# A change to a kernel

A Trainium2 kernel in Tile for eight cores. Each change is traced through the code before it is run; then its result is given, and at the end why.

## The inputs

From the reference program:

~~~python
kernel_name = 'mk_seq_preln_d2_jaxref_r8_8dbafa'
~~~

The reference program's inputs, by name, type and shape, before any split over the cores:

~~~text
L0_attn_hidden_states: bfloat16 [16, 512, 128]
L0_attn_w_attn: bfloat16 [384, 128]
L0_attn_b_attn: bfloat16 [384]
L0_attn_w_proj: bfloat16 [128, 128]
L0_attn_b_proj: bfloat16 [128]
L0_ffn_Wg: bfloat16 [128, 8]
L0_ffn_bg: bfloat16 [8]
L0_ffn_W1: bfloat16 [8, 128, 512]
L0_ffn_b1: bfloat16 [8, 512]
L0_ffn_W2: bfloat16 [8, 512, 128]
L0_ffn_b2: bfloat16 [8, 128]
L1_attn_w_Q: bfloat16 [128, 128]
L1_attn_w_K: bfloat16 [128, 128]
L1_attn_w_V: bfloat16 [128, 128]
L1_ffn_w_gate: bfloat16 [352, 128]
L1_ffn_w_up: bfloat16 [352, 128]
L1_ffn_w_down: bfloat16 [128, 352]
~~~

## The kernel

This version passes the check below.

~~~python
import ml_dtypes
import numpy as np
import concourse.bass as bass
from concourse import mybir
BF = mybir.dt.bfloat16
F32 = mybir.dt.float32
FR = mybir.dt.float32r
H16 = mybir.dt.float16
I32 = mybir.dt.int32
ALU = mybir.AluOpType
ACT = mybir.ActivationFunctionType
AX = mybir.AxisListType
NSEQ = 2
T = 512
E = 128
H = 16
NE = 8
FF = 512
IW = 352
EPS = 1e-5
SC = float(8 ** -0.5)
TIE = 1.0 + 2.0 ** -22
MAGIC = 1.5 * 2.0 ** 22
L1SHIFT = 3.0
DVE_NS = {"tensor_scalar": 0.6, "tensor_tensor": 1.05, "tensor_copy": 0.9, "scalar_tensor_tensor": 1.05,
          "tensor_reduce": 1.05, "reciprocal": 6.4, "bn_stats": 22.0, "bn_aggr": 5.0, "max": 5.0}
POOL_NS = {"tensor_tensor": 2.3, "tensor_scalar": 10.0, "affine_select": 1.0}
UNIT_US = (0.87, 0.87, 1.1, 1.1, 0.93, 0.93)
LIM0 = 8.0 * 76.0 ** 2
LIM1 = 8.0 * 14.0 ** 2
LIM1_MEAN = 8.0 * 3.2 ** 2
WARM0, WARM1, WARM2, WARM3 = 5, 6, 1, 2
class Costed:
    def __init__(self, eng, now, chain, ns_col, fixed):
        self.eng, self.now, self.chain, self.ns_col, self.fixed, self.t = eng, now, chain, ns_col, fixed, 0.0
    def __getattr__(self, name):
        f = getattr(self.eng, name)
        if self.ns_col and name not in self.ns_col:
            return f
        def call(*a, **k):
            cost = self.fixed
            if self.ns_col:
                ap = a[1] if name == "tensor_reduce" else a[0] if a else k["out"]
                n = float(np.prod(ap.shape[1:]))
                cost += 1e-3 * (160.0 if k.get("op") == ALU.pow else self.ns_col[name]) * n
                self.t = max(self.t, self.now[0]) + cost
            self.chain[0] = max(self.chain[0] + cost + 0.13, self.t, self.now[0] + cost)
            return f(*a, **k)
        return call
def input_shard_spec():
    return {"L0_attn_hidden_states": (("core_a", "core_b", "hbm"), None, None)}
def kernel(tc, ins, outs):
    nc = tc.nc
    out = outs[0]
    S, SP, now, chain = nc.scalar, nc.sync, [0.0], [0.0]
    V, G = Costed(nc.vector, now, chain, DVE_NS, 0.065), Costed(nc.gpsimd, now, chain, POOL_NS, 0.1)
    PE = Costed(nc.tensor, now, chain, None, 0.6)
    ident_np = np.eye(128, dtype=np.float32)
    hm_np = np.zeros((128, 12), np.float32)
    for p in range(128):
        hm_np[p, (p // 8) % 8] = 1.0
        hm_np[p, 8 + (p // 8) % 4] = 1.0
    const_np = np.concatenate([ident_np, hm_np, np.full((128, 4), -0.5, np.float32), np.full((128, 1), -L1SHIFT, np.float32)], axis=1)
    sel_np = np.zeros((128, 3, 128), np.float32)
    for p in range(128):
        for k in range(3):
            sel_np[p, k, 32 * k + p // 8] = 1.0
    const_d = nc.inline_tensor(const_np)
    sel_d = nc.inline_tensor(sel_np.reshape(128, 384).astype(ml_dtypes.bfloat16))
    zero_d = nc.inline_tensor(np.zeros((1, NE * FF // 2), np.float32))
    from contextlib import ExitStack
    with ExitStack() as st:
        cp = st.enter_context(tc.sbuf_pool(name="const", bufs=1))
        wk = st.enter_context(tc.sbuf_pool(name="work", bufs=2))
        pt_pool = st.enter_context(tc.sbuf_pool(name="pt", bufs=4))
        ps_sc = st.enter_context(tc.psum_pool(name="ps_sc", bufs=2))
        ps_o = st.enter_context(tc.psum_pool(name="ps_o", bufs=2))
        ps_m = st.enter_context(tc.psum_pool(name="ps_m", bufs=2))
        st.enter_context(tc.manual_schedule(engines={mybir.EngineType.PE, mybir.EngineType.Activation, mybir.EngineType.Pool}))
        def ct(shape, dt, name):
            return cp.tile(shape, dt, name=name)
        va0 = ct([128, 4, 2, 1088], FR, "va0")
        for kb in range(4):
            eng = (V, G, G, G)[kb]
            eng.memset(va0[:, kb].bitcast(F32), 0.0)
            vk = va0[:, kb].rearrange("p g (h x) -> p g h x", x=136)
            eng.memset(vk[:, 0, :, 64:72].bitcast(F32), 1.0)
            eng.memset(vk[:, 1, :, 0:8].bitcast(F32), 1.0)
        xin = ct([128, NSEQ, 4, E], BF, "xin")
        xd = ins["L0_attn_hidden_states"]
        SP.dma_start(out=xin[:, 0], in_=xd[0].rearrange("(n p) e -> p n e", p=128))
        cst = ct([128, 145], F32, "cst")
        S.dma_start(out=cst[:], in_=const_d[:])
        wa = ct([128, 3, E], BF, "wa")
        S.dma_start(out=wa[:], in_=ins["L0_attn_w_attn"].rearrange("(c p) e -> p c e", p=128))
        wp = ct([128, E], BF, "wp")
        for b in range(2):
            SP.dma_start(out=wp[:, 64 * b:64 * b + 64].rearrange("p (a c) -> p a c", a=2),
                         in_=ins["L0_attn_w_proj"].rearrange("p (a b c) -> p b a c", a=2, b=2)[:, b])
        ba = ct([128, 3], BF, "ba")
        SP.dma_start(out=ba[:], in_=ins["L0_attn_b_attn"].rearrange("(c p) -> p c", p=128))
        bvp = ct([128, 1], BF, "bvp")
        for a in range(2):
            for b in range(2):
                o = 256 + 64 * a + 32 * b
                SP.dma_start(out=bvp[64 * b + 32 * a:64 * b + 32 * a + 32, :],
                             in_=ins["L0_attn_b_attn"][o:o + 32].rearrange("(p o) -> p o", o=1))
        bpb = ct([128, E], BF, "bpb")
        SP.dma_start(out=bpb[:], in_=ins["L0_attn_b_proj"].rearrange("(o e) -> o e", o=1).broadcast_to([128, E]))
        SP.dma_start(out=xin[:, 1], in_=xd[1].rearrange("(n p) e -> p n e", p=128))
        wg = ct([128, NE], BF, "wg")
        SP.dma_start(out=wg[0:127], in_=ins["L0_ffn_Wg"][0:127, :])
        SP.dma_start(out=wg[127:128], in_=ins["L0_ffn_bg"].rearrange("(o x) -> o x", o=1))
        wgr = ct([128, NE], BF, "wgr")
        G.memset(wgr[96:128], 0.0)
        SP.dma_start(out=wgr[0:127], in_=ins["L0_ffn_Wg"][127:128, :].broadcast_to([127, NE]))
        wraw = ct([128, 2 * NE * FF], BF, "wraw")
        w1, w1r = (wraw[:, NE * FF * i:NE * FF * (i + 1)].rearrange("p (x f) -> p x f", x=NE) for i in range(2))
        SP.dma_start(out=w1[0:127], in_=ins["L0_ffn_W1"][:, 0:127, :].rearrange("x d f -> d x f"))
        SP.dma_start(out=w1[127:128], in_=ins["L0_ffn_b1"].rearrange("(o x) f -> o x f", o=1))
        SP.dma_start(out=w1r[127:128].rearrange("p x f -> p (x f)").bitcast(F32), in_=zero_d[:])
        SP.dma_start(out=w1r[0:127], in_=ins["L0_ffn_W1"][:, 127:128, :].rearrange("x d f -> d x f").broadcast_to([127, NE, FF]))
        w2 = ct([128, NE, 4, E], BF, "w2")
        for e in range(NE):
            SP.dma_start(out=w2[:, e], in_=ins["L0_ffn_W2"][e].rearrange("(c p) d -> p c d", p=128))
        b2p = ct([128, E], BF, "b2p")
        G.memset(b2p[:], 0.0)
        SP.dma_start(out=b2p[0:NE, :], in_=ins["L0_ffn_b2"][:, :])
        wqkv1 = ct([128, 3, E], BF, "wqkv1")
        for i, n in enumerate(("w_Q", "w_K", "w_V")):
            SP.dma_start(out=wqkv1[:, i], in_=ins["L1_attn_" + n][:, :])
        wf = ct([128, 1120], BF, "wf")
        G.memset(wf[96:128, IW + 256:IW + 384], 0.0)
        G.memset(wf[96:128, IW + 640:IW + 768], 0.0)
        SP.dma_start(out=wf[:, 0:IW], in_=ins["L1_ffn_w_down"][:, :])
        for k, n in enumerate(("w_gate", "w_up")):
            o = IW + 384 * k
            wd = ins["L1_ffn_" + n]
            SP.dma_start(out=wf[:, o:o + 256].rearrange("p (c e) -> p c e", c=2),
                         in_=wd[0:256, :].rearrange("(c p) e -> p c e", p=128))
            SP.dma_start(out=wf[0:96, o + 256:o + 384], in_=wd[256:352, :])
        idb = ct([128, 128], BF, "idb")
        V.tensor_copy(idb[:], cst[:, 0:128])
        idf = cst[:, 0:128]
        idh = ct([128, 128], H16, "idh")
        V.tensor_copy(idh[:], cst[:, 0:128])
        hm0, hm1 = cst[:, 128:136], cst[:, 136:140]
        mhalf = cst[:, 140:144]
        shift1 = cst[:, 144:145]
        baf = ct([128, 3], F32, "baf")
        V.tensor_copy(baf[:], ba[:])
        selb = ct([128, 3, 128], BF, "selb")
        S.dma_start(out=selb[:].rearrange("p a b -> p (a b)"), in_=sel_d[:])
        oneb = ct([16, 128], BF, "oneb")
        G.memset(oneb[:], 1.0)
        bad = ct([128, 2 * NSEQ], F32, "bad")
        kp0 = ct([16, 8], F32, "kp0")
        G.memset(kp0[:], 0.0)
        x_f = ct([128, NSEQ, 4, E], F32, "x_f")
        junk = x_f[:, 1].rearrange("p t e -> p (t e)").bitcast(BF)[:, 0:512]
        V.memset(junk, 0.0)
        pj = ps_sc.tile([128, 2, 512], F32, name="pj", tag="sc")
        def warm(n, w=512):
            for _ in range(n):
                PE.matmul(pj[:, 0, 0:w], junk[:, 0:128], junk[:, 0:w], start=True, stop=True)
        bkm = ct([128, 8], F32, "bkm")
        V.tensor_scalar(bkm[:], hm0, baf[:, 1:2], None, op0=ALU.mult)
        warm(WARM0)
        pw = ps_m.tile([128, 4, 128], BF, name="pw", tag="m")
        for c in range(3):
            PE.transpose(pw[:, c], wa[:, c], idb[:])
        PE.transpose(pw[:, 3], wp[:], idb[:])
        wT = ct([128, 4, 128], FR, "wT")
        S.activation(wT[:], pw[:], ACT.Copy)
        rst = ct([128, NSEQ, 4, H], F32, "rst")
        vv0 = va0[:].rearrange("p k g (h x) -> p k g h x", x=136)
        def ln_stats(src, nt):
            stt = wk.tile([128, nt, 6], F32, name="stt", tag="stt")
            mv = wk.tile([128, nt, 2], F32, name="mv", tag="mv")
            rs = wk.tile([128, nt], F32, name="rs", tag="rs")
            for t in range(nt):
                V.bn_stats(stt[:, t], src[:, t])
                V.bn_aggr(mv[:, t], stt[:, t])
            G.tensor_scalar(rs[:], mv[:, :, 1], EPS, None, op0=ALU.add)
            G.tensor_tensor(rs[:], rs[:], mhalf[:, 0:nt], op=ALU.pow)
            return mv, rs
        def norm_T(s, src, dt, res, const_col=False, head=False):
            mv, rs = ln_stats(src, 4)
            yield
            w = 127 if const_col else E
            xn = wk.tile([128, 4, E], F32 if dt == FR else dt, name="xn", tag="xn")
            if const_col:
                G.memset(xn[:, :, 127:128], 1.0)
            for t in range(4):
                V.tensor_scalar(xn[:, t, 0:w], src[:, t, 0:w], mv[:, t, 0:1], rs[:, t:t + 1],
                                op0=ALU.subtract, op1=ALU.mult)
                if t == 1:
                    yield
            yield 1
            if head:
                warm(WARM1)
            pT = ps_m.tile([128, T], F32 if dt == FR else dt, name="pT", tag="m")
            for t in range(4):
                PE.transpose(pT[:, t * 128:(t + 1) * 128], xn[:, t], idf if dt == FR else idh[:])
            xT = wk.tile([128, T], dt, name="xT", tag="xT")
            yield 0
            if head:
                S.activation(xT[:], pT[:], ACT.Copy)
                warm(WARM2)
            else:
                V.tensor_copy(xT[:], pT[:])
            yield 2
            res["xT"] = xT
        def qkv(s, wq, wkk, wv, dt, res, bq=None, bk=None, act_q=False):
            xT = res["xT"]
            pq = ps_m.tile([128, T], F32, name="pq", tag="m")
            PE.matmul(pq[:], wq, xT[:], start=True, stop=True)
            qT = wk.tile([128, T], dt, name="qT", tag="qT")
            pk = ps_m.tile([128, T], F32, name="pk", tag="m")
            PE.matmul(pk[:], wkk, xT[:], start=True, stop=True)
            yield
            nm = 8 if dt == FR else 4
            if dt == FR:
                km = wk.tile([128, nm, T], dt, name="km", tag="km")
            else:
                res["scr"] = raw = wk.tile([128, 4096], F32, name="kmr", tag="km")
                km = raw[:, 0:1024].bitcast(H16).rearrange("p (v t) -> p v t", v=4)
            kT = wk.tile([128, T], dt, name="kT", tag="kT", bufs=1)
            q2 = wk.tile([128, T], BF, name="q2", tag="q2", bufs=1)
            k2 = wk.tile([128, T], BF, name="k2", tag="k2", bufs=1)
            if act_q:
                S.activation(k2[:], pk[:], ACT.Square, bias=bk)
                S.activation(q2[:], pq[:], ACT.Square, bias=bq)
                S.activation(qT[:], pq[:], ACT.Identity, bias=bq)
                V.tensor_scalar(kT[:], pk[:], bk, None, op0=ALU.add)
            elif bq is None:
                V.tensor_copy(kT[:], pk[:])
                V.tensor_copy(qT[:], pq[:])
            else:
                V.tensor_scalar(kT[:], pk[:], bk, None, op0=ALU.add)
                V.tensor_scalar(qT[:], pq[:], bq, None, op0=ALU.add)
            mask = hm0 if dt == FR else hm1
            if not res.get("slow"):
                mk = wk.tile([128, nm], F32, name="mk", tag="mk")
                yield from check(s, 0 if dt == FR else 1, qT, kT, q2, k2, act_q, mk[:], mask)
                mask = mk[:]
            if dt == H16:
                pv = ps_m.tile([128, 4, H, 8], F32, name="pv", tag="m")
                for t in range(4):
                    PE.matmul(pv[:, t], xT[:, t * 128:(t + 1) * 128], wv, start=True, stop=True)
            for v in range(nm):
                V.tensor_scalar(km[:, v], kT[:], mask[:, v:v + 1], None, op0=ALU.mult)
                if v % 2:
                    yield
            if dt == FR:
                res["qkv"] = (qT, km, va0)
            else:
                va = wk.tile([128, 4, H, 9], H16, name="va1", tag="va1")
                G.memset(va[:, :, :, 8:9], 1.0)
                V.tensor_copy(va[:, :, :, 0:8], pv[:])
                yield
                res["qkv"] = (qT, km, va)
        def check(s, layer, qT, kT, q2, k2, squared, mk, mask):
            if layer:
                V.tensor_tensor(k2[:], kT[:], kT[:], op=ALU.mult)
                V.tensor_tensor(q2[:], qT[:], qT[:], op=ALU.mult)
            elif not squared:
                for d, a in ((k2, kT), (q2, qT)):
                    for o in (0, 256):
                        G.tensor_tensor(d[:, o:o + 256], a[:, o:o + 256], a[:, o:o + 256], op=ALU.mult)
                        yield 2
            if layer:
                kb = wk.tile([128, 2], F32, name="kb", tag="kb")
                kb2 = wk.tile([128, 1], BF, name="kb2", tag="kb2")
                V.tensor_reduce(kb[:, 0:1], kT[:], axis=AX.X, op=ALU.add)
                V.tensor_scalar(kb[:, 1:2], kb[:, 0:1], (LIM1 / LIM1_MEAN) ** 0.5 / T, None, op0=ALU.mult)
                V.tensor_tensor(kb2[:], kb[:, 1:2], kb[:, 1:2], op=ALU.mult)
            yield 2
            pn = ps_m.tile([128, 4, 128], F32, name="pn", tag="m")
            pf = pn[:].rearrange("p a b -> p (a b)")
            PE.matmul(pf, selb[:, 1], k2[:], start=True, stop=False)
            if layer:
                PE.matmul(pf, selb[:, 2], kb2[:, 0:1].broadcast_to([128, T]), start=False, stop=False)
            PE.matmul(pf, selb[:, 0], q2[:], start=False, stop=True)
            yield
            rm = wk.tile([128, 4], F32, name="rm", tag="rm")
            V.tensor_reduce(rm[:], pn[:], axis=AX.X, op=ALU.max)
            fl = wk.tile([16, 4], BF, name="fl", tag="fl")
            pr = wk.tile([16, 4], F32, name="pr", tag="pr")
            kc = wk.tile([16, 8], F32, name="kc", tag="kc")
            if layer == 0:
                V.tensor_copy(kp0[:, 3:7], rm[32:48])
                V.tensor_tensor(kc[:, 1:7], kp0[:, 1:7], kp0[:, 0:6], op=ALU.max)
                V.tensor_tensor(kc[:, 0:4], kc[:, 3:7], kc[:, 1:5], op=ALU.max)
                V.tensor_tensor(pr[:], rm[0:16], kc[:, 0:4], op=ALU.mult)
                V.tensor_scalar(fl[:], pr[:], LIM0, None, op0=ALU.is_gt)
            else:
                V.tensor_reduce(kc[:, 0:1], rm[0:16], axis=AX.X, op=ALU.max)
                V.tensor_reduce(kc[:, 1:2], rm[32:48], axis=AX.X, op=ALU.max)
                V.tensor_copy(kc[:, 2:3], rm[64:80, 0:1])
                V.tensor_scalar(pr[:, 0:2], kc[:, 1:3], kc[:, 0:1], None, op0=ALU.mult)
                V.tensor_scalar(fl[:, 0:2], pr[:, 0:2], LIM1, None, op0=ALU.is_gt)
            yield 3
            n = 2 if layer else 4
            pc = ps_m.tile([128, 1], F32, name="pc", tag="m")
            for i in range(n):
                PE.matmul(pc[:], oneb[:], fl[:, i:i + 1], start=i == 0, stop=i == n - 1)
            yield
            V.scalar_tensor_tensor(mk, pc[:, 0:1].broadcast_to(list(mask.shape)), 0.5, mask, op0=ALU.is_lt, op1=ALU.mult)
            V.tensor_scalar(bad[:, 2 * layer + s:2 * layer + s + 1], pc[:], 0.5, None, op0=ALU.is_gt)
        def true_max(s, layer, res):
            qT, km, va = res["qkv"]
            ms = wk.tile([128, 4, H], F32, name="ms", tag="ms", bufs=1)
            n = 16 // km.shape[1]
            for qb in range(4):
                w = 128 * (qb + 1) if layer == 0 else T
                for h in range(H):
                    r = slice(128 // n * (h // (16 // n)), 128 // n * (h // (16 // n)) + 128 // n)
                    sc = ps_sc.tile([128, 512], F32, name="scm", tag="sc")
                    PE.matmul(sc[:, 0:w], qT[r, qb * 128:(qb + 1) * 128], km[r, h % (16 // n), 0:w], start=True, stop=True)
                    cp_ = wk.tile([128, T], F32, name="cpm", tag="fxn", bufs=1)
                    V.tensor_copy(cp_[:, 0:w], sc[:, 0:w])
                    if layer == 0:
                        G.affine_select(out=cp_[:, w - 128:w], in_=cp_[:, w - 128:w], pattern=[[-1, 128]],
                                        compare_op=ALU.is_ge, fill=-3e38, base=0, channel_multiplier=1)
                    V.tensor_reduce(ms[:, qb, h:h + 1], cp_[:, 0:w], axis=AX.X, op=ALU.max)
            pm = ps_m.tile([16, T], F32, name="pmx", tag="m")
            for qb in range(4):
                PE.transpose(pm[:, qb * 128:(qb + 1) * 128], ms[:, qb], idf)
            mT = wk.tile([128, T], BF, name="mT", tag="q2", bufs=1)
            V.memset(mT[:], 0.0)
            V.tensor_scalar(mT[0:16], pm[:], -1.0, None, op0=ALU.mult)
            res["mT"] = mT
        def v0(res, g):
            pv = ps_m.tile([128, 4, 8, 8], F32, name="pv0", tag="m")
            for t in range(4):
                PE.matmul(pv[:, t], res["xT"][:, t * 128:(t + 1) * 128],
                          wT[:, 2].rearrange("p (a b c) -> p a b c", a=2, b=2)[:, :, g], start=True, stop=True)
            yield
            V.tensor_copy(vv0[:, :, g, :, 64 * g:64 * g + 8], pv[:])
            res["v%d" % g] = True
            yield
        def score(dst, res, h, kb, lo, hi):
            qT, km, va = res["qkv"]
            mT = res.get("mT")
            n = 16 // km.shape[1]
            r = slice(128 // n * (h // (16 // n)), 128 // n * (h // (16 // n)) + 128 // n)
            PE.matmul(dst, km[r, h % (16 // n), kb * 128:(kb + 1) * 128], qT[r, lo:hi],
                      start=True, stop=mT is None)
            if mT is not None:
                PE.matmul(dst, idb[:, h:h + 1].broadcast_to([128, 128]), mT[:, lo:hi], start=False, stop=True)
        def units0(res, done):
            us = []
            for hf in range(2):
                box = {}
                for v in range(8):
                    for part in ((0, 1) if hf else (1,)):
                        us.append(unit0(res, box, hf, v, part, done if (v % 4, part) == (3, 1) else None))
            return us
        def unit0(res, box, hf, v, part, done):
            q0, c, g, hs = hf * 256, {}, v // 4, (v, 8 + v)
            def sco():
                c["sc"] = sc = ps_sc.tile([128, 2, 512], F32, name="sc", tag="sc")
                if part == 0:
                    for kb in range(2):
                        for j in range(2):
                            score(sc[:, j, kb * 256:kb * 256 + 256], res, hs[j], kb, 256, 512)
                else:
                    for j in range(2):
                        score(sc[:, j, 0:256], res, hs[j], 2 * hf, q0, q0 + 256)
                    for j in range(2):
                        score(sc[:, j, 256:384], res, hs[j], 2 * hf + 1, q0 + 128, q0 + 256)
            def act():
                c["pt"] = pt = pt_pool.tile([128, 2, 512], FR, name="pt0", tag="pt")
                n = 384 if part else 512
                S.activation(pt[:, :, 0:n], c["sc"][:, :, 0:n], ACT.Exp, scale=SC)
                if part:
                    dg = pt[:].rearrange("p j (a b) -> p j a b", b=256)[:, :, :, 0:128]
                    G.affine_select(out=dg, in_=dg, pattern=[[0, 2], [0, 2], [1, 128]],
                                    compare_op=ALU.is_ge, fill=0.0, base=0, channel_multiplier=-1)
            def post():
                va = res["qkv"][2]
                assert res["v%d" % g]
                if "po" not in box:
                    box["po"] = ps_o.tile([128, 2, 256], F32, name="po0", tag="o")
                po, pt = box["po"], c["pt"]
                for j in range(2):
                    h8 = 4 * j + v % 4
                    st_ = lambda kb: va[:, kb, g, h8 * 128:h8 * 128 + 128]
                    first, last = v % 4 == 0 and j == 0, v % 4 == 3 and j == 1
                    if part == 0:
                        for kb in range(2):
                            PE.matmul(po[:, g], st_(kb), pt[:, j, kb * 256:kb * 256 + 256],
                                      start=first and kb == 0, stop=False)
                    else:
                        PE.matmul(po[:, g], st_(2 * hf), pt[:, j, 0:256], start=first and hf == 0, stop=False)
                        PE.matmul(po[:, g, 128:256], st_(2 * hf + 1), pt[:, j, 256:384], start=False, stop=last)
                if done:
                    done(hf, g, box["po"])
            return sco, act, post
        def units1(res, spans, done):
            us = []
            for t0, nt in spans:
                box = {}
                for i, (g, v) in enumerate((g, v) for g in range(2) for v in range(4)):
                    hs = (8 * g + v, 8 * g + 4 + v)
                    for k2 in range(nt):
                        kbs = range(4) if nt == 1 else range(2 * k2, 2 * k2 + 2)
                        ends = (i == 0 and k2 == 0, i == 7 and k2 == nt - 1)
                        us.append(unit1(res, box, t0, nt, hs, kbs, ends, done))
            return us
        def unit1(res, box, t0, nt, hs, kbs, ends, done):
            c, n = {}, 128 * nt
            def sco():
                c["sc"] = sc = ps_sc.tile([128, 2, len(kbs), n], F32, name="sc1", tag="sc")
                for k, kb in enumerate(kbs):
                    for j in range(2):
                        score(sc[:, j, k], res, hs[j], kb, t0 * 128, t0 * 128 + n)
            def act():
                c["pt"] = pt = pt_pool.tile([128, 2, len(kbs), n], H16, name="pt1", tag="pt")
                S.activation(pt[:], c["sc"][:], ACT.Exp, scale=SC, bias=-L1SHIFT)
            def post():
                va = res["qkv"][2]
                if "po" not in box:
                    box["po"] = ps_o.tile([128, nt, H, 9], F32, name="po1", tag="o")
                po, pt = box["po"], c["pt"]
                work = [(j, k, q) for j in range(2) for k in range(len(kbs)) for q in range(nt)]
                for j, k, q in work:
                    PE.matmul(po[:, q, hs[j]], pt[:, j, k, q * 128:(q + 1) * 128], va[:, kbs[k], hs[j]],
                              start=ends[0] and (j, k, q) == work[0], stop=ends[1] and (j, k, q) == work[-1])
                if ends[1]:
                    done(t0, nt, box["po"])
            return sco, act, post
        def units_moe(s, res, done):
            us = []
            for e in range(NE):
                box = {}
                for c2 in range(2):
                    us.append(unit_moe(s, res, box, e, c2, done if (e, c2) == (NE - 1, 1) else None))
            return us
        def unit_moe(s, res, box, e, c2, done):
            c = {}
            def sco():
                c["sc"] = sc = ps_sc.tile([128, 2, T], F32, name="sch", tag="sc")
                for k in range(2):
                    ch = c2 * 2 + k
                    PE.matmul(sc[:, k], w1s[:, e, ch * 128:(ch + 1) * 128], res["xT"][:], start=True, stop=True)
            def act():
                c["h"] = h = wk.tile([128, 2, T], H16, name="hT", tag="hT", bufs=4)
                S.activation(h[:], c["sc"][:], ACT.Gelu)
            def post():
                if "py" not in box:
                    box["py"] = ps_o.tile([128, 4, E], F32, name="py", tag="o")
                py = box["py"]
                for t in range(4):
                    for k in range(2):
                        PE.matmul(py[:, t], c["h"][:, k, t * 128:(t + 1) * 128], w2[:, e, 2 * c2 + k],
                                  start=(c2, t, k) == (0, 0, 0), stop=(c2, t, k) == (1, 3, 1))
                while "wt" not in res:
                    next(res["route"])
                if c2 == 1:
                    for t in range(4):
                        V.scalar_tensor_tensor(x_f[:, s, t], py[:, t], res["wt"][:, t, e:e + 1], x_f[:, s, t],
                                               op0=ALU.mult, op1=ALU.add)
                if done:
                    done()
            return sco, act, post
        bias_bc = ct([128, E], F32, "bias_bc")
        bvb = ct([128, 128], FR, "bvb")
        def bias_prep():
            V.tensor_copy(bvb[:], bvp[:, 0:1].broadcast_to([128, 128]))
            yield
            pb = ps_m.tile([128, E], F32, name="pb", tag="m")
            PE.matmul(pb[:], bvb[:], wT[:, 3], start=True, stop=True)
            yield
            V.tensor_tensor(bias_bc[:], pb[:], bpb[:], op=ALU.add)
            yield
        def pre0(s, res, act_q=False):
            yield from norm_T(s, xin[:, s], FR, res, head=act_q)
            yield from qkv(s, wT[:, 0], wT[:, 1], wT[:, 2], FR, res, baf[:, 0:1], baf[:, 1:2], act_q)
        def post0(s, hf, po):
            for t in range(2 * hf, 2 * hf + 2):
                G.tensor_tensor(x_f[:, s, t], xin[:, s, t], bias_bc[:], op=ALU.add)
            sm = wk.tile([128, 256], F32, name="sm", tag="sm")
            rr = wk.tile([128, 256], F32, name="rr", tag="rr")
            aT = wk.tile([128, 256], FR, name="aT", tag="aT")
            half = [(g, slice(64 * g, 64 * g + 64), slice(64 - 64 * g, 128 - 64 * g)) for g in range(2)]
            for g, o, z in half:
                V.tensor_copy(sm[o], po[z, g])
            yield
            V.reciprocal(rr[:], sm[:])
            yield 2
            for g, o, z in half:
                V.tensor_tensor(aT[o], po[o, g], rr[o], op=ALU.mult)
            yield 3
            pp = ps_m.tile([128, 2, E], F32, name="pp", tag="m")
            for t in range(2):
                PE.matmul(pp[:, t], aT[:, t * 128:(t + 1) * 128], wT[:, 3], start=True, stop=True)
            yield
            V.tensor_tensor(x_f[:, s, 2 * hf:2 * hf + 2], x_f[:, s, 2 * hf:2 * hf + 2], pp[:], op=ALU.add)
            yield
        w1s = ct([128, NE, FF], FR, "w1s")
        wgs = ct([128, NE], FR, "wgs")
        def moe_prep():
            V.tensor_tensor(wgs[:], wg[:], wgr[:], op=ALU.subtract)
            for e in range(NE):
                for o in (0, 256):
                    G.tensor_tensor(w1s[:, e, o:o + 256], w1[:, e, o:o + 256], w1r[:, e, o:o + 256], op=ALU.subtract)
                    yield 2
        wpad = ct([128, NSEQ, 4, 128], H16, "wpad")
        def late_init():
            G.memset(wpad[:], 0.0)
            yield
        def moe_pre(s, res):
            yield from norm_T(s, x_f[:, s], FR, res, const_col=True)
            res["route"] = route(s, res)
            if s == 0 or "slow" in res:
                yield from res["route"]
        def route(s, res):
            zT = res["xT"]
            pg = ps_m.tile([128, 4, NE], F32, name="pg", tag="m")
            for t in range(4):
                PE.matmul(pg[:, t], zT[:, t * 128:(t + 1) * 128], wgs[:], start=True, stop=True)
            yield
            lg = wk.tile([128, 4, NE], F32, name="lg", tag="lg")
            V.tensor_copy(lg[:], pg[:])
            mx = wk.tile([128, 4, 8], F32, name="mx", tag="mx")
            for t in range(4):
                V.max(mx[:, t], lg[:, t])
            dl = wk.tile([128, 4], F32, name="dl", tag="dl")
            V.tensor_tensor(dl[:], mx[:, :, 0], mx[:, :, 1], op=ALU.subtract)
            yield 2
            th = wk.tile([128, 4], F32, name="th", tag="th")
            S.activation(th[:], dl[:], ACT.Tanh, scale=0.5)
            yield 2
            w2v = wk.tile([128, 4], F32, name="w2v", tag="w2v")
            V.tensor_scalar(w2v[:], th[:], -0.5, 0.5, op0=ALU.mult, op1=ALU.add)
            m1 = wk.tile([128, 4, NE], F32, name="m1", tag="m1")
            m2 = wk.tile([128, 4, NE], F32, name="m2", tag="m2")
            bc = lambda a: a.broadcast_to([128, 4, NE])
            V.tensor_tensor(m1[:], lg[:], bc(mx[:, :, 0:1]), op=ALU.is_ge)
            V.tensor_tensor(m2[:], lg[:], bc(mx[:, :, 1:2]), op=ALU.is_ge)
            V.tensor_tensor(m1[:], m1[:], bc(th[:].rearrange("p (t o) -> p t o", o=1)), op=ALU.mult)
            V.tensor_tensor(m2[:], m2[:], bc(w2v[:].rearrange("p (t o) -> p t o", o=1)), op=ALU.mult)
            wt = wk.tile([128, 4, NE], F32, name="wt", tag="wt")
            V.tensor_tensor(wt[:], m1[:], m2[:], op=ALU.add)
            V.tensor_copy(wpad[:, s, :, 0:NE], wt[:])
            res["wt"] = wt
            yield 3
            pwt = ps_m.tile([128, 4, 128], H16, name="pwt", tag="m")
            for t in range(4):
                PE.transpose(pwt[:, t], wpad[:, s, t], idh[:])
            yield
            wtT = wk.tile([128, 4, 128], H16, name="wtT", tag="wtT")
            V.tensor_copy(wtT[:], pwt[:])
            yield 2
            pb2 = ps_m.tile([128, 4, E], F32, name="pb2", tag="m")
            for t in range(4):
                PE.matmul(pb2[:, t], wtT[:, t], b2p[:], start=True, stop=True)
            yield
            V.tensor_tensor(x_f[:, s], x_f[:, s], pb2[:], op=ALU.add)
            yield
        def fp4(dst, src, nb, pool, tg, scr=None):
            n = nb * 16
            v3 = lambda a: a.rearrange("p (b k) -> p b k", k=16)
            if scr is None:
                own = lambda w, k: pool.tile([128, w], F32, name=tg + k, tag=("fx" if tg == "fx" else "f") + k, bufs=1)
            else:
                own = lambda w, k: scr(w)
            am, sc_, ri = own(nb, "am"), own(nb, "sc"), own(nb, "ri")
            xn, pw_ = own(n, "xn"), own(n, "pw")
            b3 = lambda a: a[:].rearrange("p (b o) -> p b o", o=1).broadcast_to([128, nb, 16])
            V.tensor_reduce(am[:], v3(src), axis=AX.X, op=ALU.max, apply_absolute_value=True)
            yield
            V.tensor_scalar(ri[:], am[:], TIE / 6.0, 1e-12, op0=ALU.mult, op1=ALU.max)
            V.tensor_scalar(sc_[:], am[:], 1.0 / 6.0, 1e-12, op0=ALU.mult, op1=ALU.max)
            V.reciprocal(ri[:], ri[:])
            yield
            V.tensor_tensor(v3(xn[:]), v3(src), b3(ri), op=ALU.mult)
            yield
            V.tensor_scalar(pw_[:].bitcast(I32), xn[:].bitcast(I32), 0x7F800000, None, op0=ALU.bitwise_and)
            yield
            V.tensor_scalar(pw_[:], pw_[:], 1.0, MAGIC, op0=ALU.max, op1=ALU.mult)
            yield
            V.tensor_tensor(xn[:], xn[:], pw_[:], op=ALU.add)
            yield
            V.tensor_tensor(xn[:], xn[:], pw_[:], op=ALU.subtract)
            yield
            V.tensor_tensor(v3(dst), v3(xn[:]), b3(sc_), op=ALU.mult)
            yield
        wgu = ct([128, 2, IW], H16, "wgu")
        wdT = ct([128, 3, E], H16, "wdT")
        def ffn_prep():
            wq = ct([128, 1120], H16, "wq")
            for k in range(2):
                yield from fp4(wq[:, 560 * k:560 * k + 560], wf[:, 560 * k:560 * k + 560], 35, wk, "wf")
            yield 1
            for k in range(2):
                p1 = ps_m.tile([128, 384], H16, name="p1", tag="m")
                for c in range(3):
                    PE.transpose(p1[:, c * 128:(c + 1) * 128], wq[:, IW + 384 * k + c * 128:IW + 384 * k + (c + 1) * 128], idh[:])
                yield
                V.tensor_copy(wgu[:, k], p1[:, 0:IW])
                yield 1
            p2 = ps_m.tile([128, 3, 128], H16, name="p2", tag="m")
            for c in range(3):
                n = 128 if c < 2 else 96
                PE.transpose(p2[0:n, c], wq[:, c * 128:c * 128 + n], idh[:])
            yield
            V.tensor_copy(wdT[:, 0:2], p2[:, 0:2])
            V.tensor_copy(wdT[0:96, 2], p2[0:96, 2])
            yield
        mine = ct([128, NSEQ, 4, E], BF, "mine")
        def send(s, t0, nt):
            last = (s, t0 + nt) == (1, 4)
            o = (4 * s + t0) * 8 * E
            every = wraw[:, o:o + nt * 8 * E].rearrange("p (r f) -> p r f", r=8)
            with tc.collective(replica_groups=[list(range(8))], shared_outs=[every], sems=1) as cc:
                (recv,) = cc.sems
                cc.remote_dma_broadcast_einops(every, mine[:, s, t0:t0 + nt].rearrange("p t e -> p (t e)"),
                                               remote_sem=recv, repeat="R p f -> S p R f")
                cc.wait_inc(recv, 16, acquire=[every])
            dst = out.rearrange("(r s) (t p) e -> s t p r e", s=2, p=128)[s]
            for t in range(nt):
                for h in range(2):
                    (S if last and h else SP).dma_start(out=dst[t0 + t, :, 4 * h:4 * h + 4],
                                                        in_=every[:, 4 * h:4 * h + 4, t * E:(t + 1) * E])
        flag_m = ct([128, 8], BF, "flag_m")
        flag_e = ct([128, 8, 8], BF, "flag_e")
        flag_f = ct([128, 2], F32, "flag_f")
        flag_i = ct([128, 1], I32, "flag_i")
        def share_flag():
            V.tensor_reduce(flag_f[:, 0:1], bad[:], axis=AX.X, op=ALU.max)
            V.tensor_copy(flag_m[:], flag_f[:, 0:1].broadcast_to([128, 8]))
            yield
            with tc.collective(replica_groups=[list(range(8))], shared_outs=[flag_e[:]], sems=1) as cc:
                (recv,) = cc.sems
                cc.remote_dma_broadcast_einops(flag_e[:], flag_m[:], remote_sem=recv, repeat="R p f -> S p R f")
                cc.wait_inc(recv, 16, acquire=[flag_e[:]])
            yield 8
            V.tensor_reduce(flag_f[:, 1:2], flag_e[:].rearrange("p a b -> p (a b)"), axis=AX.X, op=ALU.max)
            V.tensor_copy(flag_i[:], flag_f[:, 1:2])
            yield
        def pre1(s, res):
            yield from norm_T(s, x_f[:, s], H16, res)
            yield from qkv(s, wqkv1[:, 0], wqkv1[:, 1], wqkv1[:, 2], H16, res)
            if s == NSEQ - 1:
                yield from share_flag()
        def post1(s, t0, nt, po):
            r = rst[:, s, t0:t0 + nt]
            V.reciprocal(r, po[:, :, :, 8])
            an = wk.tile([128, nt, E], F32, name="an1", tag="an1")
            V.tensor_tensor(an[:].rearrange("p q (h d) -> p q h d", h=H), po[:, :, :, 0:8],
                            r.rearrange("p q (h o) -> p q h o", o=1).broadcast_to([128, nt, H, 8]), op=ALU.mult)
            yield
            xh = x_f[:, s, t0:t0 + nt]
            V.tensor_tensor(xh, xh, an[:], op=ALU.add)
            yield
            yield from ffn(s, t0, nt)
        def ffn(s, t0, nt):
            mv, rs = ln_stats(x_f[:, s, t0:t0 + nt], nt)
            yield
            xn = wk.tile([128, nt, E], F32, name="xn3", tag="xn3", bufs=1)
            for t in range(nt):
                V.tensor_scalar(xn[:, t], x_f[:, s, t0 + t], mv[:, t, 0:1], rs[:, t:t + 1],
                                op0=ALU.subtract, op1=ALU.mult)
            yield
            xq = wk.tile([128, nt, E], H16, name="xq", tag="xq")
            yield from fp4(xq[:].rearrange("p t e -> p (t e)"), xn[:].rearrange("p t e -> p (t e)"), nt * 8, wk, "fx")
            yield 3
            px = ps_o.tile([128, nt, 128], H16, name="px", tag="o")
            for t in range(nt):
                PE.transpose(px[:, t], xq[:, t], idh[:])
            yield
            xqT = wk.tile([128, nt, 128], H16, name="xqT", tag="xqT")
            V.tensor_copy(xqT[:], px[:])
            yield
            fillh.append(ffn_h(s, t0, nt, xqT, None if slow else {(0, 0): (0, 0), (1, 0): (1, 0), (1, 2): (0, 0), (1, 3): (0, 1536)}.get((s, t0))))
        lock, slow = [None], []
        def ffn_h(s, t0, nt, xqT, where):
            scr = None
            if where:
                base, pos = R1[where[0]]["scr"], [1024 + where[1]]
                def scr(w):
                    pos[0] += w
                    return base[:, pos[0] - w:pos[0]]
            yield
            if scr:
                hh, th = scr(nt * IW).rearrange("p (t e) -> p t e", t=nt), scr(IW)
            else:
                hh = wk.tile([128, nt, IW], F32, name="hh", tag="hh", bufs=1)
                th = wk.tile([128, IW], F32, name="tht", tag="tht", bufs=1)
            me = object()
            for t in range(nt):
                while lock[0] not in (None, me):
                    yield 0
                    chain[0] = now[0]
                lock[0] = me
                pg = ps_m.tile([128, IW], F32, name="pgt", tag="m")
                PE.matmul(pg[:], xqT[:, t], wgu[:, 0], start=True, stop=True)
                pu = ps_m.tile([128, IW], F32, name="pup", tag="m")
                PE.matmul(pu[:], xqT[:, t], wgu[:, 1], start=True, stop=True)
                yield 1
                S.activation(th[:], pg[:], ACT.Tanh, scale=0.5)
                yield
                V.scalar_tensor_tensor(th[:], th[:], 1.0, pg[:], op0=ALU.add, op1=ALU.mult)
                yield
                V.scalar_tensor_tensor(hh[:, t], th[:], 0.5, pu[:], op0=ALU.mult, op1=ALU.mult)
                lock[0] = None
                yield 2
            hq = wk.tile([128, nt, IW], H16, name="hq", tag="hq")
            yield from fp4(hq[:].rearrange("p t e -> p (t e)"), hh[:].rearrange("p t e -> p (t e)"), nt * 22, wk, "fh", scr)
            yield 3
            ph = ps_m.tile([128, nt, 3, 128], H16, name="ph", tag="m")
            for t in range(nt):
                for c in range(3):
                    n = 128 if c < 2 else 96
                    PE.transpose(ph[0:n, t, c], hq[:, t, c * 128:c * 128 + n], idh[:])
            yield 2
            hqT = wk.tile([128, nt, 3, 128], H16, name="hqT", tag="hqT")
            V.tensor_copy(hqT[:, :, 0:2], ph[:, :, 0:2])
            V.tensor_copy(hqT[0:96, :, 2], ph[0:96, :, 2])
            yield 2
            pd = ps_m.tile([128, nt, E], F32, name="pd", tag="m")
            for t in range(nt):
                for c in range(3):
                    n = 128 if c < 2 else 96
                    PE.matmul(pd[:, t], hqT[0:n, t, c], wdT[0:n, c], start=(c == 0), stop=(c == 2))
            yield
            V.tensor_tensor(mine[:, s, t0:t0 + nt], x_f[:, s, t0:t0 + nt], pd[:], op=ALU.add)
            yield
            send(s, t0, nt)
            yield
        from collections import deque
        R0, RM, R1 = ([{} for s in range(NSEQ)] for _ in range(3))
        crit, fill, fillh = deque(), deque(), deque()
        ready, done_at = {}, {}
        def step(q, n=1, backlog=1e9, width=1):
            for g in list(q)[:width]:
                m = n
                while m and ready.get(id(g), 0) <= now[0] + 0.3 and V.t - now[0] <= backlog:
                    chain[0] = done_at.get(id(g), now[0])
                    try:
                        w = next(g)
                    except StopIteration:
                        ready.pop(id(g), None)
                        done_at.pop(id(g), None)
                        q.remove(g)
                        break
                    done_at[id(g)] = chain[0]
                    ready[id(g)] = chain[0] if w else 0
                    m -= 1
        def drain(q):
            while q:
                now[0] = max(now[0], ready.get(id(q[0]), 0))
                step(q, 1)
        def after0(s):
            def done(hf, g, po):
                if hf == 1 and s == 0:
                    crit.append(v0(R0[1], g)) if g == 0 else crit.appendleft(v0(R0[1], g))
                if g == 1:
                    crit.append(post0(s, hf, po))
                    if hf == 1:
                        crit.append(moe_pre(s, RM[s]))
            return done
        def after1(s):
            return lambda t0, nt, po: fill.append(post1(s, t0, nt, po))
        stages = [
            (units0(R0[0], after0(0)), [pre0(1, R0[1])], [late_init(), moe_prep()]),
            (units0(R0[1], after0(1)), [], []),
            (units_moe(0, RM[0], lambda: crit.append(pre1(0, R1[0]))), [], [ffn_prep()]),
            (units_moe(1, RM[1], lambda: crit.append(pre1(1, R1[1]))), [], []),
            (units1(R1[0], ((0, 2), (2, 2)), after1(0)), [], []),
            (units1(R1[1], ((0, 2), (2, 1), (3, 1)), after1(1)), [], []),
        ]
        for _ in pre0(0, R0[0], act_q=True):
            pass
        warm(WARM3)
        LAG = 2
        V.t = G.t = now[0]
        pend = deque()
        first = True
        for k, (us, cr, fi) in enumerate(stages):
            if first:
                us[0][0]()
                first = False
            crit.extend(cr)
            fill.extend(fi)
            for i, u in enumerate(us):
                if i + 1 < len(us):
                    us[i + 1][0]()
                elif k + 1 < len(stages):
                    drain(crit)
                    stages[k + 1][0][0][0]()
                    if k == 2:
                        crit.append(RM[1]["route"])
                now[0] += UNIT_US[k]
                u[1]()
                if k == 0 and i < 2:
                    for _ in v0(R0[0], i):
                        pass
                    if i == 1:
                        for _ in bias_prep():
                            pass
                pend.append(u[2])
                if len(pend) > LAG:
                    pend.popleft()()
                step(crit, 6, 1e9, 2 if k == 3 else 1)
                if k >= 2:
                    step(fill, 20, 2.0 if crit else 4.0)
                    step(fillh, 20, 4.0, 3)
                elif i >= 8:
                    step(fill, 1, 2.0)
        while pend:
            pend.popleft()()
        while crit or fill or fillh:
            now[0] += 0.2
            step(crit)
            step(fill, 3)
            step(fillh, 2, 1e9, 3)
        def run(gen):
            for _ in gen:
                pass
        def run_units(us):
            for u in us:
                for f in u:
                    f()
        unsafe = nc.values_load(flag_i[0:1, 0:1], min_val=0, max_val=1)
        slow.append(True)
        with tc.If(unsafe > 0):
            for s in range(NSEQ):
                r0, rm_, r1 = {"slow": True}, {"slow": True}, {"slow": True}
                run(pre0(s, r0))
                run(v0(r0, 0))
                run(v0(r0, 1))
                true_max(s, 0, r0)
                run_units(units0(r0, lambda hf, g, po: run(post0(s, hf, po)) if g else None))
                run(moe_pre(s, rm_))
                run_units(units_moe(s, rm_, None))
                run(norm_T(s, x_f[:, s], H16, r1))
                run(qkv(s, wqkv1[:, 0], wqkv1[:, 1], wqkv1[:, 2], H16, r1))
                true_max(s, 1, r1)
                def finish(t0, nt, po):
                    run(post1(s, t0, nt, po))
                    while fillh:
                        run(fillh.popleft())
                run_units(units1(r1, ((0, 2), (2, 2)), finish))
~~~

## The check

Each version is built for the chip and then run in the instruction-level simulator with its race detector on. The run must end, and the outputs must be finite and agree with the reference within bounds. A version can fail by a data race, a semaphore race, a deadlock, NaN or inf, wrong values, a read of memory that it has not written, or a refusal by the build. The simulator fills memory that was never written with NaN and refuses most reads of bytes that still belong to an earlier tile. Tile gives a tile its slot at its first write; tiles of one tag take their slots in the order in which the code first writes them, while other ready work may be reordered; a deadlock over slots is found when the kernel is built. The race detector takes semaphore waits and drains, with what follows from them, as order. Queue order serves between TensorE's matmuls and transposes, except in the row-tile case below; on another engine it does not order a compute instruction's write after an earlier compute instruction's read, whatever the distance. It also counts as data races, when nothing orders them, two engines on one PSUM bank and 32-partition quadrant, reads included; two matmuls from different row tiles of one tiling mode into one bank and quadrant; and two Pool instructions in which different Q7 cores both read or both write the same 16 partitions, the cores being counted from each operand's start partition. A wait on an engine's compute instruction covers its earlier compute instructions. Most reads of SBUF or PSUM bytes last written under another tensor's name are refused, padding included.

## Change 1, to the kernel above

~~~diff
--- before.py
+++ after.py
@@ -43,7 +43,8 @@
                 ap = a[1] if name == "tensor_reduce" else a[0] if a else k["out"]
                 n = float(np.prod(ap.shape[1:]))
                 cost += 1e-3 * (160.0 if k.get("op") == ALU.pow else self.ns_col[name]) * n
-                self.t = max(self.t, self.now[0]) + cost
+                wait = self.chain[0] if self.chain[0] - self.t > 0.5 else 0.0
+                self.t = max(self.t, self.now[0], wait) + cost
             self.chain[0] = max(self.chain[0] + cost + 0.13, self.t, self.now[0] + cost)
             return f(*a, **k)
         return call
~~~

### Trace

1. The diff has one hunk, in `Costed.__getattr__.call`. `self.t` for V and G now also takes `wait`, which is `chain[0]` whenever that exceeds `self.t` by more than 0.5. No tile, bank, tag, shape, semaphore or operand changes. What moves is the build-time pacing in `step` and `drain`, and so the order in which generators emit code.

2. Who moves `chain[0]`? PE is Costed with `ns_col` None and `fixed` 0.6, so each matmul or transpose runs `self.chain[0] + cost + 0.13`, adding 0.73. Only `step` (and the lock loop in `ffn_h`) sets it back, with `chain[0] = done_at.get(id(g), now[0])`. The `sco`, `act` and `post` closures run outside `step`, so they leave a growing stale value. Before the change that value never reached `V.t` or `G.t`; now it does.

3. Start of the loop. `pre0(0)` and the warms run with `now` at 0 and no reset: about 30 PE calls give about 22, and V and G costs carry `chain` well above 35. `V.t = G.t = now[0]` zeroes the clocks but not `chain`. Stage 0, i=0: two `sco` calls add 8 × 0.73, `now` becomes 0.87, then `G.affine_select` sees `chain` far above `G.t` and `G.t` jumps to about 45. `v0(R0[0], 0)` runs `V.tensor_copy`, so `V.t` also lands above 40.

4. Does that only delay work, or does something depend on timing? `crit` is emptied by `drain(crit)` at each stage end. The `assert res["v%d" % g]` holds: `v0(R0[1], 0)` is drained with stage 0, and `v0(R0[1], 1)` goes in by `appendleft` and yields only None, so it finishes in one `step(crit, 6, ...)` at stage 1, i=1. That suspicion closes.

5. `fill` has no drain. It holds `late_init()` (two steps) and `moe_prep()` (16 pieces of `w1s`, each followed by `yield 2`). In stages 0 and 1 it runs only through `elif i >= 8: step(fill, 1, 2.0)`, which needs `V.t - now[0] <= backlog`, that is 2.0. In stage 0 `now` ends at 24 × 0.87 = 20.9 while `V.t` is above 35. So none of the 16 chances advances `fill`.

6. End of stage 0: `drain` raises `now` to the inflated ready times (`check` squares on G, whose clock has followed `chain` at roughly 6 per unit). Afterwards `V.t` is about `now`+3. Take that `now` as 0.
Stage 1, i=0 and 1: `crit` is empty at i=0, so `chain` keeps growing, and `affine_select` takes `G.t` to about 16. At i=2 `post0(0, 1)` calls `G.tensor_tensor`, putting `chain` near 17.7; the V copies then lift `V.t` there, and the reciprocal to about 20. Its `yield 2` blocks `crit`. The backlog test first holds near `now` = 18, about i=20.

7. Chances left: about i=20 to 23, four steps. `late_init` takes two. At most the first `moe_prep` step follows; it writes `wgs` and `w1s[:, 0, 0:256]`. Its G call returns `chain` = `G.t`, which by then is far above 100, because `affine_select` has followed a `chain` that was not reset for many units. `ready` is therefore far past `now`, and a second piece cannot be emitted in stage 1 before the drain at i=23.

8. Who reads next? After `drain(crit)`, `stages[2][0][0][0]()` emits unit 0's `sco`: `w1s[:, e, ch * 128:(ch + 1) * 128]` with e=0, columns 0 to 255. Stage 2, i=0 begins with `us[1][0]()`, reading columns 256 to 511 of e=0, before that iteration's `step(fill, 20, ...)`. The second piece likely has no earlier write in program order, so Tile can give the PE no dependency on it. The bytes are unwritten when the matmul is emitted, and the later write becomes a write after that read.

9. Is the estimate sensitive? If no `moe_prep` step fits in stage 1, `route` in the drained `moe_pre(0)` reads `wgs` unwritten, which is the same kind of fault sooner. Escaping needs two pieces by the end of stage 1, against a `G.t` that runs about 6 per unit while `now` runs 0.87. Later stages drain `crit`; slot cycles there are not needed for the verdict.

10. Weighing: the diff is only a pacing model, but `moe_prep` finished in time through that pacing alone. The forecast is a PE read of `w1s` (or `wgs`) before anything writes it, certain on every schedule because it lies in emission order. A refusal by the build or NaN is a less likely form of the same fault.

Verdict before the run: it reads memory that it has not written, or goes out of bounds (chance of passing: 7 in 100).

### Result

The version read memory that it had not written, or went out of bounds.

~~~text
concourse.bass_interp.WorkerFailure: Worker process crashed during simulation: 1 (exit code 1), 2 (exit code 1), 3 (exit code 1), 4 (exit code 1), 5 (exit code 1), 6 (exit code 1), 7 (exit code 1), 8 (exit code 1)
Worker 1 raised RuntimeError: Attempt to read data for sbuf tensor wgs_218 (id: 35) accessed memory that's uninitialized
(The other workers' errors are in this exception's `raised`, and on stderr.)
~~~

## Trying a fix

Steps 2, 5 and 9 found it. The unwritten `wgs_218` (id 35) on Worker 1 is step 9's `route` read. A repair must complete `moe_prep` before stage 1 and stop stale `chain[0]` entering V and G outside `step`; both keep the new `wait`.

~~~diff
--- before.py
+++ after.py
@@ -460,4 +460,5 @@
                 while "wt" not in res:
                     next(res["route"])
+                chain[0] = now[0]
                 if c2 == 1:
                     for t in range(4):
@@ -793,8 +794,11 @@
                 elif k + 1 < len(stages):
                     drain(crit)
+                    if k == 0:
+                        drain(fill)
                     stages[k + 1][0][0][0]()
                     if k == 2:
                         crit.append(RM[1]["route"])
                 now[0] += UNIT_US[k]
+                chain[0] = now[0]
                 u[1]()
                 if k == 0 and i < 2:
~~~

`drain(fill)` emits `late_init` and all of `moe_prep` before stage 1, while `moe_pre(0)` is queued only in stage 1, so `wgs` and every `w1s` piece precede their readers. The Pool pieces wait only for loads and add no tagged tile. The resets keep later pacing near the passing version. The remaining risk is a slot cycle over `ps_o`, `xqT` or `hq` in the last stages, where `wait` still shifts `fill` and `fillh`; it is smaller than the chance of passing. Chance of passing: 70 in 100.

The patched version passed the check.

The run confirms that the patch ends the unwritten read; nothing ran on a chip. It keeps `wait`. It adds more order than needed: "must complete `moe_prep` before stage 1" is too strong, since `wgs` is first needed in `route` and `w1s` at stage 2. It gives up spreading the subtractions over stage 1's Pool work. The second "must" is too strong as well: `drain(fill)` alone puts the writes of `wgs` and `w1s` before their readers in emission order. The `chain[0]` resets bear on the pacing, from stage 0 on, and neither part was tested alone. Chunks (0, 0) and (1, 2), sharing `R1[0]["scr"]`, still lack a guard.

## Why change 1 failed

The deciding rule is that program order is emission order for Tile: a matmul emitted before the only write of its operand gets no dependency on that write. The rule comes from the code and the message. Before the change only the pacing estimates protected the read, with no guard. A chip would be harmed: the router logits would be computed from whatever bytes the tile held (not run).

The trace in hindsight. Steps 2 and 9 decided it. Step 3 is false twice: "well above 35" is about 33.9 (30 PE calls at 0.73 plus about 12 of V and G), and "`G.t` jumps to about 45" is about 40.4. Step 5 is false in that `now` does not end stage 0 at 20.9: the drain comes before the last of the 16 chances and lifts `now`. Its conclusion stands, since `V.t` is far ahead at the first 15 chances and about 2.3 ahead, still over 2.0, at the last. Step 7's "four steps" is false: the message shows that `fill` had fewer than three before the read. At i=23 the fill step also comes after the drain that emits `route`. The later figures of step 6 are low: `G.t` reaches about 19, the reciprocal takes `V.t` to about 23, and the backlog test does not hold before that drain. Step 8's later read of `w1s` would also be unwritten (not run); in the patched version `drain(fill)` puts both writes ahead of their readers. The result settles the doubt in step 9: no `moe_prep` step fitted.

To carry over. When a change alters the cost clocks that pace emission of generators, check whether any producer sits in a queue gated by those clocks and undrained before its consumer is emitted.
